# A change to a kernel

A Trainium2 kernel in raw Bass. Each change is traced through the code before it is run; then its result is given, and at the end why.

## The inputs

From the reference program:

~~~python
kernel_name = 'mk_adaln_ffn_d1_seqx_r4_26e5df'
_drawn_inputs = setup_inputs
def setup_inputs(seed: int=0):
    np.random.seed(seed)
    _w = jnp.asarray
    def _rec_inputs():
        import jax
        import jax.numpy as jnp
        _rk = jax.random.key(seed)
        x = -7.109e-05 + 0.9999 * jax.random.normal(jax.random.fold_in(_rk, 1), (128, 64, 1024), jnp.float32)
        _lenS = 64 - jax.random.randint(jax.random.fold_in(_rk, 7), (128,), 0, max(1, 64 // 4) + 1, jnp.int32)
        _lenS2 = 64 - jax.random.randint(jax.random.fold_in(_rk, 8), (128,), 0, max(1, 64 // 4) + 1, jnp.int32)
        itok_B_0_15 = jax.random.randint(jax.random.fold_in(_rk, 11), (128,), 0, 16, jnp.int32)
        return (x, itok_B_0_15)
    x, itok_B_0_15 = _rec_inputs()
    def _L0_cond_setup():
        import jax, jax.numpy as jnp
        import numpy as np
        B, C, T = (64, 64, 1024)
        S, D = (16, 64)
        key = jax.random.key(seed)
        k1, k2, k3 = jax.random.split(key, 3)
        x = jax.random.normal(k1, (B, C, T), dtype=jnp.float32)
        condition = jax.random.randint(k2, (B,), 0, S, dtype=jnp.int64)
        bound = float(np.sqrt(6.0 / C))
        weights = jax.random.uniform(k3, (S, C, D), dtype=jnp.float32, minval=-bound, maxval=bound)
        return {'x': x, 'condition': condition, 'weights': weights}
    _L0_cond_all = _L0_cond_setup()
    _L0_cond_in = {k: v for k, v in _L0_cond_all.items() if k in ('weights',)}
    del _L0_cond_all
    def _L0_ffn_setup():
        import jax, jax.numpy as jnp
        import numpy as np
        BATCH, TOK, DIM, OUT = (4, 512, 1024, 1024)
        E, R, TOP_K = (8, 16, 2)
        SCALING = 16.0 / R
        key = jax.random.key(seed)
        ks = jax.random.split(key, 6)
        return {'x': jax.random.normal(ks[0], (BATCH, TOK, DIM), dtype=jnp.float32), 'W_base': jax.random.normal(ks[1], (OUT, DIM), dtype=jnp.float32) / np.sqrt(DIM), 'b_base': jax.random.normal(ks[2], (OUT,), dtype=jnp.float32) * 0.01, 'W_gate': jax.random.normal(ks[3], (E, DIM), dtype=jnp.float32) * 0.01, 'A': jax.random.normal(ks[4], (E, R, DIM), dtype=jnp.float32) / np.sqrt(DIM), 'B': jax.random.normal(ks[5], (OUT, OUT // OUT * R * 0 + R), dtype=jnp.float32)[None].repeat(E, 0) * 0.0 + jax.random.normal(ks[5], (E, OUT, R), dtype=jnp.float32) * 0.02}
    _L0_ffn_all = _L0_ffn_setup()
    _L0_ffn_in = {k: v for k, v in _L0_ffn_all.items() if k in ('W_base', 'b_base', 'W_gate', 'A', 'B')}
    del _L0_ffn_all
    return {'x': x, 'itok_B_0_15': itok_B_0_15, 'L0_cond_weights': _L0_cond_in['weights'], 'L0_ffn_W_base': _L0_ffn_in['W_base'], 'L0_ffn_b_base': _L0_ffn_in['b_base'], 'L0_ffn_W_gate': _L0_ffn_in['W_gate'], 'L0_ffn_A': _L0_ffn_in['A'], 'L0_ffn_B': _L0_ffn_in['B']}
def setup_inputs(seed=0):
    import zlib
    import numpy as np
    out = dict(_drawn_inputs(seed))
    spreads = {}
    factors = {'L0_ffn_b_base': 8.0}
    for name, (base, spread) in spreads.items():
        noise = np.random.default_rng([zlib.crc32(name.encode()), seed]).standard_normal(out[name].shape)
        drawn = base * np.exp(spread * noise) if base else spread * noise
        out[name] = jnp.asarray(drawn.astype(out[name].dtype))
    for name, factor in factors.items():
        out[name] = (out[name] * factor).astype(out[name].dtype)
    return out
~~~

## The kernel

This version passes the check below. Parts that the changes do not touch are left out, as marked.

~~~python
from contextlib import ExitStack
import concourse.bass as bass
from concourse import mybir
F32 = mybir.dt.float32
F32R = mybir.dt.float32r
I32 = mybir.dt.int32
U32 = mybir.dt.uint32
BF16 = mybir.dt.bfloat16
ALU = mybir.AluOpType
ACT = mybir.ActivationFunctionType
P = 128
BANK = 512
BASE_COLS = [312, 448, 264]
L, Q, R = 0, 1, 2
B11, B21, B22, NT4, T1, T2, T3 = range(7)
A11, A12, A21, A22 = range(4)
WARM_UP = 10
def adaln_ffn(nc, x, x_t, cond, cond_w, w_t, b_t, b_base, out):
    ROWS, T = x.shape
    C, S, D = cond_w.shape
    ER, O = b_t.shape
    COLS = w_t.shape[1]
    HG = COLS - O
# ... lines 24 to 26 left out
    KT = T // P
    KH = KT // 2
    PAIRS = TILES // 2
    width = [n + HG * (c == L) for c, n in enumerate(BASE_COLS)]
# ... lines 31 to 34 left out
    NS = width[Q]
    assert C == D == P // 2 and ER == P and E == 8 and sum(BASE_COLS) == O and width[L] == NS <= BANK
    with ExitStack() as ctx:
        def sb(name, shape, dt=F32):
            return ctx.enter_context(nc.sbuf_tensor(name, shape, dt))
        def shared(name, other, shape):
            with nc.sbuf_tensor(name, shape, F32) as whole:
# ... lines 42 to 52 left out
        r_hi = sb("r_hi", [P, KT, width[R]], F32R)
        r_raw, r_lo = shared("r_raw", "r_lo", [P, KT, width[R]])
# ... lines 55 to 59 left out
        raw = [sb(f"raw{j}", [P, KH, P]) for j in range(4)]
        a_hi = [sb(f"a_hi{j}", [P, KH, P], F32R) for j in range(4)]
        a_lo = [sb(f"a_lo{j}", [P, KH, P], F32R) for j in range(4)]
# ... lines 63 to 67 left out
        z_sum, z_lo = zip(*[shared(f"z_sum{t}", f"z_lo{t}", [P, COLS]) for t in range(2)])
# ... lines 69 to 80 left out
        ps_1 = psum("ps_1")
        ps_6 = psum("ps_6")
        ps_5 = psum("ps_5")
        ps_r = psum("ps_r")
# ... lines 85 to 88 left out
        s2_hi, s2_lo, s2 = s_hi[S2_AT], s_lo[S2_AT], s_sum[S2_AT]
        s3_hi, s3_lo, s3 = s_hi[S3_AT], s_lo[S3_AT], s_sum[S3_AT]
        s1_hi, s1_lo, s1 = s_hi[S1_AT], s_lo[S1_AT], s_sum[S1_AT]
# ... lines 92 to 96 left out
        s_w_in = {g: [sem(f"w{g}_in{h}") for h in range(2)] for g in ("B11", "B21", "B12", "B22")}
# ... lines 98 to 106 left out
        s_r_lo = sem("r_lo_made")
        s_b_hi = sem("b_hi_made")
        s_b_lo = sem("b_lo_made")
        s_w0_hi = {g: sem(f"{g}_hi_made") for g in ("B11", "B21", "B12", "B22")}
        s_w0_lo = {g: sem(f"{g}_lo_made") for g in ("B11", "B21", "B12", "B22")}
        s_t_sum = {t: sem(f"T{t}_summed") for t in (1, 2, 3, 4)}
        s_t_hi = {t: sem(f"T{t}_hi_made") for t in (1, 2, 3, 4)}
        s_t_lo = {t: sem(f"T{t}_lo_made") for t in (1, 2, 3, 4)}
        s_raw_in = [sem(f"raw{j}_in") for j in range(4)]
        s_a_hi = [sem(f"a{j}_hi_ready") for j in range(4)]
        s_a_lo = [sem(f"a{j}_lo_ready") for j in range(4)]
        s_s_sum = {j: sem(f"S{j}_summed") for j in (1, 2, 3, 4)}
        s_s_hi = {j: sem(f"S{j}_hi_ready") for j in (1, 2, 3, 4)}
        s_s_lo = {j: sem(f"S{j}_lo_ready") for j in (1, 2, 3, 4)}
        s_p = {j: sem(f"P{j}_summed") for j in (1, 2, 3, 4, 5, 6, 7)}
        s_r_sum = [sem(f"zR{t}_summed") for t in range(2)]
        s_q_half = sem("pair0_zaQ_half")
        s_p1_out = sem("P1_copied")
        s_u2 = sem("P1_P6_added")
        s_u3 = sem("P1_P6_P7_added")
        s_z_sum = {(t, c): sem(f"z{t}{c}_added") for t, c in ((0, Q), (1, L), (1, Q))}
        s_z_hi = [[sem(f"z{t}{c}_hi_ready") for c in range(3)] for t in range(2)]
        s_z_lo = [[sem(f"z{t}{c}_lo_ready") for c in range(3)] for t in range(2)]
# ... lines 130 to 135 left out
        s_mixed = [[sem(f"mixed{t}{c}") for c in range(3)] for t in range(2)]
# ... lines 137 to 148 left out
        s_hwt_lo = sem("hwt_lo_ready")
# ... lines 150 to 152 left out
        def cols(c):
            return slice(at[c], at[c] + width[c])
# ... lines 155 to 160 left out
        def pairs(engine, first, step):
            first()
            with engine.Fori(2, PAIRS - 1) as p:
                step(p, False)
            step(PAIRS - 1, True)
        block = ctx.enter_context(nc.Block())
        @block.sync
        def _(sp):
            w_src = w_t.rearrange("(k p) n -> p k n", p=P)
            home = {"B11": (T1, 0, L), "B21": (NT4, 1, L), "B12": (T3, 0, Q), "B22": (T2, 1, Q)}
            def load_w(g):
                at_g, half, c = home[g]
                for h in range(2):
                    sp.dma_start(w_sum[:, at_g, ks(h), :],
                                 w_src[:, half * KH + 2 * h:half * KH + 2 * h + 2, cols(c)]).then_inc(s_w_in[g][h], 16)
            def load_r(j):
                sp.dma_start(r_raw[:, ks(j), :], w_src[:, ks(j), cols(R)]).then_inc(s_r_in[j], 16)
            def load_raw(p, j):
                tile, half = 2 * p + j // 2, j % 2
                src = x_t[tile] if isinstance(tile, int) else \
                    x_t[bass.ds(tile, 1)].rearrange("a p k r -> (a p) k r")
                sp.dma_start(raw[j][:], src[:, half * KH:(half + 1) * KH, :]).then_inc(s_raw_in[j], 16)
            def load_x(p, t):
                sp.dma_start(o_sb[t][:], x[bass.ds((2 * p + t) * P, P), :]).then_inc(s_x_in[t], 16)
            def store(p, t):
                sp.wait_ge(s_out[t][(Q, R)[t]], p + 1)
# ... lines 187 to 199 stand in the diff
            load_w("B12")
            load_w("B22")
            for j in (A11, A21, A22):
                sp.wait_ge(s_a_lo[j], 1)
                load_raw(1, j)
            for c in range(3):
                sp.dma_start(bias[:, at[c]:at[c] + BASE_COLS[c]],
                             b_base[:, base(c)].to_broadcast([P, BASE_COLS[c]])).then_inc(s_bias_in, 16)
            sp.dma_start(b_raw[:], b_t).then_inc(s_b_in, 16)
            load_x(0, 0)
            sp.wait_ge(s_a_lo[A12], 1)
            load_raw(1, A12)
            load_x(0, 1)
            def step(p, last, first=False):
# ... lines 214 to 220 stand in the diff
                if not last:
                    sp.wait_ge(s_a_lo[A21], p + 1)
                    load_raw(p + 1, A21)
                    sp.wait_ge(s_a_lo[A22], p + 1)
# ... lines 225 to 232 stand in the diff
                load_x(p, 1)
            pairs(sp, lambda: step(1, False, True), step)
            for t, c in ((0, L), (0, R), (0, Q), (1, L), (1, Q), (1, R)):
                sp.wait_ge(s_out[t][c], PAIRS)
                sp.dma_start(out[(TILES - 2 + t) * P:(TILES - 1 + t) * P, base(c)], o_sb[t][:, base(c)])\
                    .then_inc(s_stored[t], 16)
            sp.wait_ge(s_stored[0], 16 * (PAIRS + 2))
            sp.wait_ge(s_stored[1], 16 * (PAIRS + 2))
        @block.gpsimd
        def _(pool):
# ... lines 243 to 247 left out
            pool.wait_ge(s_mix_clear, 3)
            pool.affine_select(out=ident[:], in_=ident[:], compare_op=ALU.not_equal, fill=1.0, base=0,
                               pattern=[[-1, P]], channel_multiplier=1).then_inc(s_ident, 1)
            def a_rest(p, j):
# ... lines 252 to 258 stand in the diff
                pool.wait_ge(s_raw_in[A22], 16 * p + 16)
                if not early:
# ... lines 261 to 267 stand in the diff
                                   ALU.subtract).then_inc(s_s_sum[2], 1)
            def sum_s3(p, early=False):
                pool.wait_ge(s_raw_in[A11], 16 * p + 16)
                pool.wait_ge(s_raw_in[A21], 16 * p + 16)
                if not early:
# ... lines 273 to 279 stand in the diff
                for b in range(2):
                    c = pool.value_load(cond_sb[0:1, bass.ds(p * 4 + t * 2 + b, 1)], min_val=0, max_val=S - 1)
                    part = slice(b * C, (b + 1) * C)
                    if b == 1:
                        pool.wait_ge(s_mix_half[t], p + 1)
                    pool.tensor_copy(mix[t][part, :, b * D:(b + 1) * D],
# ... lines 286 to 292 stand in the diff
            for t in range(2):
                fetch_mix(0, t)
            def prepare(p):
                a_rest(p, A11)
                a_rest(p, A12)
                sum_s3(p)
                sum_s1(p)
                s_rest(p, 3, s3[:], s3_hi, s3_lo)
                sum_s2(p)
# ... lines 302 to 316 stand in the diff
                pool.wait_ge(s_mixed[0][Q], p)
                fetch_mix(p, 0)
                pool.wait_ge(s_mixed[1][R], p)
                fetch_mix(p, 1)
# ... lines 321 to 327 stand in the diff
            act.wait_ge(s_one, 1)
            act.activation(e[:], one[:, 0:1], ACT.Exp).then_inc(s_warm, 1)
            def a_top(p, j):
# ... lines 331 to 337 stand in the diff
                act.copy(r_hi[:, ks(j), :], r_raw[:, ks(j), :]).then_inc(s_r_hi, 1)
            def w_top(g, to, at_g, h):
                act.wait_ge(s_w_in[g][h], 16)
                act.copy(w_hi[:, to, ks(h), :], w_sum[:, at_g, ks(h), :]).then_inc(s_w0_hi[g], 1)
            def t_top(t, at_g):
                act.wait_ge(s_t_sum[t], 1)
                act.copy(w_hi[:, at_g], w_sum[:, at_g]).then_inc(s_t_hi[t], 1)
# ... lines 345 to 351 stand in the diff
                    act.wait_ge(s_out[1 - t][c], p + t)
                act.copy(ps_out[c][:, 0:width[c]], bias[:, cols(c)]).then_inc(s_seed[c], 1)
            def exps(i):
                act.wait_ge(s_top, i + 1)
                act.activation(e[:], top[:, 0:1], ACT.Exp, bias=top[:, 1:2], scale=-1.0).then_inc(s_e, 1)
            def hwt_top(i):
                act.wait_ge(s_hwt, i + 1)
# ... lines 359 to 378 stand in the diff
                w_top("B12", T3, T3, h)
            act.wait_ge(s_p[2], 1)
            z_top(0, L, ps_1[:, 0:NS])
            w_top("B22", B22, T2, 0)
            act.wait_ge(s_p[4], 1)
            z_top(1, L, ps_6[:, 0:NS])
            w_top("B22", B22, T2, 1)
# ... lines 386 to 388 left out
            seed(0, 0, L, True)
            seed(0, 0, R, True)
            seed(0, 0, Q, True)
            t_top(1, T1)
# ... lines 393 to 402 stand in the diff
            a_top(1, A12)
            act.wait_ge(s_p[5], 1)
            z_top(1, Q, ps_r[:, 0:NS])
# ... lines 406 to 448 stand in the diff
                act.wait_ge(s_p[1], p + 1)
                act.copy(z_sum[1][:, cols(L)], ps_1[:, 0:NS]).then_inc(s_p1_out, 1)
                hwt_top(2 * p - 1)
                act.wait_ge(s_p[6], p + 1)
                sum_top(p, 4, raw[A12][:], s2_hi)
                act.wait_ge(s_p[2], p + 1)
                z_top(0, L, ps_1[:, 0:NS])
                seed(p, 0, L)
                act.wait_ge(s_r_sum[0], p + 1)
                z_top(0, R, ps_r[:, 0:width[R]])
                seed(p, 0, R)
                seed(p, 0, Q)
                if not last:
                    a_top(p + 1, A11)
                exps(2 * p)
                if not last:
                    a_top(p + 1, A12)
                    sum_top(p + 1, 3, s3[:], s3_hi)
# ... lines 467 to 480 left out
                act.wait_ge(s_r_sum[1], p + 1)
# ... lines 482 to 488 left out
            act.wait_ge(s_r_sum[1], PAIRS)
            z_top(1, R, ps_r[:, 0:width[R]])
        @block.vector
        def _(dve):
# ... lines 493 to 495 left out
            def r_rest(j):
                dve.wait_ge(s_r_hi, j + 1)
                dve.tensor_tensor(r_lo[:, ks(j), :], r_raw[:, ks(j), :], as_f32(r_hi[:, ks(j), :]),
                                  ALU.subtract).then_inc(s_r_lo, 1)
            def w_rest(g, hi, lo, at_g, h):
                dve.wait_ge(s_w0_hi[g], h + 1)
                dve.tensor_tensor(w_target(lo)[:, ks(h), :], w_sum[:, at_g, ks(h), :],
                                  as_f32(w_hi[:, hi, ks(h), :]), ALU.subtract).then_inc(s_w0_lo[g], 1)
# ... lines 504 to 508 left out
            def t_rest(t, at_g):
                dve.wait_ge(s_t_hi[t], 1)
                dve.tensor_tensor(w_lo[:, at_g], w_sum[:, at_g], as_f32(w_hi[:, at_g]),
                                  ALU.subtract).then_inc(s_t_lo[t], 1)
            def z_rest(p, t, c, whole):
                dve.wait_ge(s_z_hi[t][c], p + 1)
                dve.tensor_tensor(z_lo[t][:, cols(c)], whole, as_f32(z_hi[t][:, cols(c)]),
                                  ALU.subtract).then_inc(s_z_lo[t][c], 1)
            def added_rest(p, t, c):
                z_rest(p, t, c, z_sum[t][:, cols(c)])
            def add(bank, other, to):
                return dve.tensor_tensor(to, bank[:, 0:NS], other, ALU.add)
            p1 = z_sum[1][:, cols(L)]
            u2 = z_sum[0][:, cols(Q)]
            u3 = z_sum[1][:, cols(Q)]
            def hwt_rest(i):
                dve.wait_ge(s_hwt_hi, i + 1)
                dve.tensor_tensor(hwt_lo[:], ps_hwt[:, 0:P], as_f32(hwt_hi[:]), ALU.subtract).then_inc(s_hwt_lo, 1)
            def output(p, t, c):
                dve.wait_ge(s_x_in[t], 16 * p + 16)
                dve.wait_ge(s_out_mm[t][c], p + 1)
                dve.tensor_tensor(o_sb[t][:, base(c)], ps_out[c][:, 0:BASE_COLS[c]], o_sb[t][:, base(c)],
                                  ALU.add).then_inc(s_out[t][c], 1)
            def rank_experts(p, t):
                i = 2 * p + t
                h, logits = ps_out[L][:, H_AT:L_AT], ps_out[L][:, L_AT:L_AT + E]
                dve.wait_ge(s_mixed[t][L], p + 1)
                dve.tensor_copy(h_sb[:, 0:ER // 2], h[:, 0:ER // 2]).then_inc(s_h, 1)
                dve.max(top[:], logits).then_inc(s_top, 1)
                dve.wait_ge(s_top, i + 1)
                dve.tensor_copy(h_sb[:, ER // 2:], h[:, ER // 2:]).then_inc(s_h, 1)
                dve.max_index(top_at[:], top[:], logits).then_inc(s_top_at, 1)
                dve.wait_ge(s_top_at, i + 1)
                for eq, j in ((eq0[:], 0), (ps_eq1, 1)):
                    dve.tensor_tensor(eq, ps_expert, top_at[:, j:j + 1].to_broadcast([P, E]),
                                      ALU.is_equal).then_inc(s_eq, 1)
            def weigh_experts(p, t):
                i = 2 * p + t
                dve.wait_ge(s_e, i + 1)
                dve.tensor_scalar(den[:], e[:], 1.0, None, ALU.add).then_inc(s_den, 1)
                dve.wait_ge(s_eq, 2 * i + 2)
                dve.scalar_tensor_tensor(ps_route, ps_eq1, e[:], eq0[:],
                                         ALU.mult, ALU.add).then_inc(s_route, 1)
                dve.wait_ge(s_den, i + 1)
                dve.reciprocal(e_inv[:], den[:]).then_inc(s_e_inv, 1)
                dve.wait_ge(s_h, 2 * i + 2)
                dve.wait_ge(s_route, i + 1)
                dve.wait_ge(s_e_inv, i + 1)
                dve.scalar_tensor_tensor(hw[:].rearrange("p (e r) -> p e r", e=E),
# ... lines 558 to 571 stand in the diff
            dve.tensor_tensor(table[:, :, 1, :], table_raw[:], as_f32(table[:, :, 0, :]),
                              ALU.subtract).then_inc(s_table_lo, 1)
            z_rest(0, 0, L, ps_1[:, 0:NS])
            w_rest("B22", B22, B22, T2, 0)
            z_rest(0, 1, L, ps_6[:, 0:NS])
            w_rest("B22", B22, B22, T2, 1)
            dve.wait_ge(s_iota, 1)
            dve.tensor_copy(ps_expert, expert[:]).then_inc(s_expert, 1)
            dve.wait_ge(s_w0_lo["B11"], 2)
            t_sum(1, T1, T3, T1)
            dve.wait_ge(s_w0_lo["B12"], 2)
            t_sum(3, T3, T2, T3)
            dve.wait_ge(s_expert, 1)
            rank_experts(0, 0)
            weigh_experts(0, 0)
            dve.wait_ge(s_b_hi, 1)
            dve.tensor_tensor(b_lo[:], b_raw[:], as_f32(b_hi[:]), ALU.subtract).then_inc(s_b_lo, 1)
            hwt_rest(0)
            z_rest(0, 0, Q, ps_5[:, 0:NS])
            output(0, 0, L)
            z_rest(0, 1, Q, ps_r[:, 0:NS])
            output(0, 0, R)
            output(0, 0, Q)
            dve.wait_ge(s_t_sum[1], 1)
            dve.wait_ge(s_t_sum[3], 1)
            dve.wait_ge(s_w0_lo["B22"], 2)
            t_sum(2, T2, T2, T1)
            rank_experts(0, 1)
            weigh_experts(0, 1)
            dve.wait_ge(s_t_sum[2], 1)
# ... lines 602 to 646 stand in the diff
                output(p - 1, 1, L)
                z_rest(p, 0, L, ps_1[:, 0:NS])
                output(p - 1, 1, Q)
                output(p - 1, 1, R)
                z_rest(p, 0, R, ps_r[:, 0:width[R]])
                rank_experts(p, 0)
                dve.wait_ge(s_p[7], p + 1)
# ... lines 654 to 660 stand in the diff
                add(ps_6, p1, p1).then_inc(s_z_sum[1, L], 1)
# ... lines 662 to 668 stand in the diff
                output(p, 0, R)
                rank_experts(p, 1)
                if last:
                    weigh_experts(p, 1)
                    output(p, 0, Q)
                    return
                z_rest(p, 1, R, ps_r[:, 0:width[R]])
                output(p, 0, Q)
                weigh_experts(p, 1)
            pairs(dve, first, step)
            hwt_rest(TILES - 1)
            z_rest(PAIRS - 1, 1, R, ps_r[:, 0:width[R]])
            for c in (L, Q, R):
                output(PAIRS - 1, 1, c)
        @block.tensor
        def _(pe):
            def product(bank, hi, lo, u_hi, u_lo, opens, closes, goes_on=False, halfway=None):
                for k in range(KH):
                    if k == KH // 2 and halfway:
                        halfway()
                    for q, (a, w) in enumerate(((hi, u_hi), (hi, u_lo), (lo, u_hi))):
                        mm = pe.matmul(bank[:, 0:w.shape[-1]], a[:, k, :], w[:, k, :],
# ... lines 691 to 693 left out
            def strassen(bank, hi, lo, g, opens, halfway=None):
                return product(bank, hi, lo, w_hi[:, g], w_lo[:, g], opens, True, not opens, halfway)
            def plain_r(bank, t, half, opens, closes):
                part = slice(half * KH, (half + 1) * KH)
                return product(bank, a_hi[2 * t + half], a_lo[2 * t + half], r_hi[:, part], r_lo[:, part],
                               opens, closes)
            def mix_chunk(p, t, c):
                pe.wait_ge(s_z_lo[t][c], p + 1)
                pe.wait_ge(s_mix[t], p + 1)
                pe.wait_ge(s_seed[c], 2 * p + t + 1)
                for q, (m, z) in enumerate(((0, z_hi), (0, z_lo), (1, z_hi))):
                    mm = pe.matmul(ps_out[c][:, 0:width[c]], mix[t][:, m, :], z[t][:, cols(c)],
                                   start=False, stop=(q == 2), skip_group_check=True)
                mm.then_inc(s_mixed[t][c], 1)
            def turn_hw(i):
                pe.wait_ge(s_hw, i + 1)
                pe.transpose(ps_hwt[:, 0:P], hw[:], ident[:]).then_inc(s_hwt, 1)
            def lora(t, c):
                for q, (h, b) in enumerate(((hwt_hi, b_hi), (hwt_hi, b_lo), (hwt_lo, b_hi))):
                    mm = pe.matmul(ps_out[c][:, 0:BASE_COLS[c]], h[:], b[:, base(c)], start=False,
                                   stop=(q == 2), skip_group_check=True)
                mm.then_inc(s_out_mm[t][c], 1)
# ... lines 716 to 732 stand in the diff
                              "B12": (w_hi[:, T3], w_hi[:, T2]), "B22": (w_hi[:, B22], w_lo[:, B22])}[g]
                a = 2 * t + half
                for k in range(KH):
                    if k == KH // 2 and halfway:
                        halfway()
                    if k % 2 == 0:
                        pe.wait_ge(s_w0_lo[g], k // 2 + 1)
                    for q, (u, v) in enumerate(((a_hi, u_hi), (a_hi, u_lo), (a_lo, u_hi))):
                        mm = pe.matmul(bank[:, 0:NS], u[a][:, k, :], v[:, k, :],
# ... lines 742 to 753 stand in the diff
            first_q(ps_5, 0, 0, "B12").then_inc(s_q_half, 1)
            pe.wait_ge(s_z_lo[0][R], 1)
            first_q(ps_r, 1, 0, "B12").then_inc(s_p[7], 1)
            mix_chunk(0, 0, L)
            first_q(ps_5, 0, 1, "B22").then_inc(s_p[3], 1)
            mix_chunk(0, 0, R)
            pe.wait_ge(s_ident, 1)
            first_q(ps_r, 1, 1, "B22", lambda: turn_hw(0)).then_inc(s_p[5], 1)
            pe.wait_ge(s_b_lo, 1)
            pe.wait_ge(s_hwt_lo, 1)
            lora(0, L)
            lora(0, R)
            mix_chunk(0, 0, Q)
            lora(0, Q)
# ... lines 768 to 823 stand in the diff
                lora(1, L)
                lora(1, Q)
                lora(1, R)
# ... lines 827 to 843 stand in the diff
                lora(0, R)
                pe.wait_ge(s_a_lo[A21], p + 1)
                plain_r(ps_r, 1, 0, True, False)
                mix_chunk(p, 1, L)
                if not last:
                    plain_r(ps_r, 1, 1, False, True).then_inc(s_r_sum[1], 1)
                mix_chunk(p, 0, Q)
                lora(0, Q)
            pairs(pe, first, step)
            p = PAIRS - 1
            plain_r(ps_r, 1, 1, False, True).then_inc(s_r_sum[1], 1)
            turn_hw(2 * p + 1)
            mix_chunk(p, 1, Q)
            pe.wait_ge(s_hwt_lo, 2 * p + 2)
            lora(1, L)
            lora(1, Q)
            mix_chunk(p, 1, R)
# ... lines 861 to 890 left out
~~~

## The check

Each version is built for the chip and then run in the instruction-level simulator with its race detector on. The run must end, and the outputs must be finite and agree with the reference within bounds. A version can fail by a data race, a semaphore race, a deadlock, NaN or inf, wrong values, a read of memory that it has not written, or a refusal by the build. The simulator fills memory that was never written with NaN and refuses most reads of bytes that still belong to an earlier tile. The race detector takes semaphore waits and drains, with what follows from them, as order. Queue order serves between TensorE's matmuls and transposes, except in the row-tile case below; on another engine it does not order a compute instruction's write after an earlier compute instruction's read, whatever the distance. It also counts as data races, when nothing orders them, two engines on one PSUM bank and 32-partition quadrant, reads included; two matmuls from different row tiles of one tiling mode into one bank and quadrant; and two Pool instructions in which different Q7 cores both read or both write the same 16 partitions, the cores being counted from each operand's start partition. A wait on an engine's compute instruction covers its earlier compute instructions. Most reads of SBUF or PSUM bytes last written under another tensor's name are refused, padding included.

## Change 1, to the kernel above

~~~diff
--- before.py
+++ after.py
@@ -187,13 +187,13 @@
                 sp.dma_start(out[bass.ds((2 * p + t) * P, P), :], o_sb[t][:]).then_inc(s_stored[t], 16)
             load_raw(0, A11)
             load_r(0)
+            load_raw(0, A21)
             load_r(1)
+            load_w("B11")
             load_raw(0, A12)
+            load_raw(0, A22)
             load_r(2)
             load_r(3)
-            load_raw(0, A21)
-            load_raw(0, A22)
-            load_w("B11")
             load_w("B21")
             for b in range(2):
                 sp.dma_start(table_raw[b * C:(b + 1) * C], cond_w).then_inc(s_table_in, 16)
@@ -214,7 +214,7 @@
                 if first:
                     sp.wait_ge(s_a_lo[A11], 2)
                 elif not last:
-                    sp.wait_ge(s_s_sum[2], p)
+                    sp.wait_ge(s_s_sum[2], p - 1)
                 if not last:
                     load_raw(p + 1, A11)
                 store(p - 1, 0)
@@ -225,8 +225,11 @@
                     load_raw(p + 1, A22)
                 sp.wait_ge(s_stored[0], 16 * p)
                 load_x(p, 0)
+                if first:
+                    sp.wait_ge(s_a_lo[A12], 2)
+                elif not last:
+                    sp.wait_ge(s_s_lo[4], p - 1)
                 if not last:
-                    sp.wait_ge(s_s_lo[4], p)
                     load_raw(p + 1, A12)
                 store(p - 1, 1)
                 sp.wait_ge(s_stored[1], 16 * p)
@@ -252,7 +255,7 @@
                 pool.wait_ge(s_a_hi[j], p + 1)
                 pool.tensor_tensor(a_lo[j][:], raw[j][:], as_f32(a_hi[j][:]), ALU.subtract).then_inc(s_a_lo[j], 1)
             def s_rest(p, j, whole, hi, lo):
-                pool.wait_ge(s_s_hi[j], p)
+                pool.wait_ge(s_s_hi[j], p - 1)
                 pool.tensor_tensor(lo[:], whole, as_f32(hi[:]), ALU.subtract).then_inc(s_s_lo[j], 1)
             def sum_s1(p, early=False):
                 pool.wait_ge(s_raw_in[A21], 16 * p + 16)
@@ -261,7 +264,7 @@
                     pool.wait_ge(s_p[5], p)
                 pool.tensor_tensor(s1[:], raw[A21][:], raw[A22][:], ALU.add).then_inc(s_s_sum[1], 1)
             def sum_s2(p, early=False):
-                pool.wait_ge(s_s_sum[1], p)
+                pool.wait_ge(s_s_sum[1], p - 1)
                 if not early:
                     pool.wait_ge(s_p[3], p)
                 pool.tensor_tensor(s2[:], s1[:], raw[A11][:],
@@ -273,7 +276,7 @@
                     pool.wait_ge(s_p[7], p)
                 pool.tensor_tensor(s3[:], raw[A11][:], raw[A21][:], ALU.subtract).then_inc(s_s_sum[3], 1)
             def sum_s4(p):
-                pool.wait_ge(s_s_sum[2], p)
+                pool.wait_ge(s_s_sum[2], p - 1)
                 pool.wait_ge(s_a_lo[A12], p + 1)
                 pool.tensor_tensor(raw[A12][:], raw[A12][:], s2[:], ALU.subtract).then_inc(s_s_sum[4], 1)
             def fetch_mix(p, t):
@@ -286,7 +289,7 @@
                                      table[part, bass.ds(c, 1), :, :].rearrange("p a h d -> p (a h) d"))\
                         .then_inc((s_mix_half, s_mix)[b][t], 1)
                 pool.wait_ge(s_mix[t], p + 1)
-            for j in (A11, A12, A21, A22):
+            for j in (A11, A21, A12, A22):
                 a_rest(0, j)
             pool.wait_ge(s_cond_in, 16)
             pool.wait_ge(s_table_lo, 1)
@@ -302,15 +305,24 @@
                 sum_s4(p)
                 s_rest(p, 2, s2[:], s2_hi, s2_lo)
                 s_rest(p, 1, s1[:], s1_hi, s1_lo)
-            sum_s3(1, True)
-            sum_s1(1, True)
-            sum_s2(1, True)
             a_rest(1, A11)
             a_rest(1, A12)
-            sum_s4(1)
-            s_rest(1, 3, s3[:], s3_hi, s3_lo)
-            s_rest(1, 1, s1[:], s1_hi, s1_lo)
-            s_rest(1, 2, s2[:], s2_hi, s2_lo)
+            a_rest(1, A21)
+            a_rest(1, A22)
+            def first():
+                pool.wait_ge(s_mixed[0][Q], 1)
+                fetch_mix(1, 0)
+                pool.wait_ge(s_mixed[1][R], 1)
+                fetch_mix(1, 1)
+                sum_s3(2, True)
+                sum_s1(2, True)
+                sum_s2(2, True)
+                a_rest(2, A11)
+                a_rest(2, A12)
+                sum_s4(2)
+                s_rest(2, 3, s3[:], s3_hi, s3_lo)
+                s_rest(2, 2, s2[:], s2_hi, s2_lo)
+                s_rest(2, 1, s1[:], s1_hi, s1_lo)
             def step(p, last):
                 a_rest(p, A21)
                 a_rest(p, A22)
@@ -321,7 +333,7 @@
                 s_rest(p, 4, raw[A12][:], s2_hi, s2_lo)
                 if not last:
                     prepare(p + 1)
-            pairs(pool, lambda: step(1, False), step)
+            pairs(pool, first, step)
         @block.scalar
         def _(act):
             act.dma_start(cond_sb[:], cond).then_inc(s_cond_in, 16)
@@ -331,7 +343,7 @@
                 act.wait_ge(s_raw_in[j], 16 * p + 16)
                 act.copy(a_hi[j][:], raw[j][:]).then_inc(s_a_hi[j], 1)
             def sum_top(p, j, whole, hi):
-                act.wait_ge(s_s_sum[j], p)
+                act.wait_ge(s_s_sum[j], p - 1)
                 act.copy(hi[:], whole).then_inc(s_s_hi[j], 1)
             def r_top(j):
                 act.wait_ge(s_r_in[j], 16)
@@ -345,7 +357,7 @@
             def z_top(t, c, whole):
                 act.copy(z_hi[t][:, cols(c)], whole).then_inc(s_z_hi[t][c], 1)
             def added_top(p, t, c):
-                act.wait_ge(s_z_sum[t, c], p)
+                act.wait_ge(s_z_sum[t, c], p - 1)
                 z_top(t, c, z_sum[t][:, cols(c)])
             def seed(p, t, c, first=False):
                 if not first:
@@ -359,20 +371,20 @@
                 act.copy(hwt_hi[:], ps_hwt[:, 0:P]).then_inc(s_hwt_hi, 1)
             a_top(0, A11)
             r_top(0)
+            a_top(0, A21)
             r_top(1)
+            for h in range(2):
+                w_top("B11", B11, T1, h)
             a_top(0, A12)
+            a_top(0, A22)
             r_top(2)
             r_top(3)
-            a_top(0, A21)
-            a_top(0, A22)
+            for h in range(2):
+                w_top("B21", B21, NT4, h)
             act.wait_ge(s_r_sum[0], 1)
             z_top(0, R, ps_r[:, 0:width[R]])
-            for h in range(2):
-                w_top("B11", B11, T1, h)
             act.wait_ge(s_r_sum[1], 1)
             z_top(1, R, ps_5[:, 0:width[R]])
-            for h in range(2):
-                w_top("B21", B21, NT4, h)
             act.wait_ge(s_table_in, 32)
             act.copy(table[:, :, 0, :], table_raw[:]).then_inc(s_table_hi, 1)
             for h in range(2):
@@ -393,10 +405,8 @@
             exps(0)
             act.wait_ge(s_b_in, 16)
             act.copy(b_hi[:], b_raw[:]).then_inc(s_b_hi, 1)
-            sum_top(1, 3, s3[:], s3_hi)
             act.wait_ge(s_q_half, 1)
             a_top(1, A11)
-            sum_top(1, 1, s1[:], s1_hi)
             hwt_top(0)
             act.wait_ge(s_p[3], 1)
             z_top(0, Q, ps_5[:, 0:NS])
@@ -406,43 +416,42 @@
             seed(0, 1, L)
             seed(0, 1, R)
             seed(0, 1, Q)
-            sum_top(1, 2, s2[:], s2_hi)
             act.wait_ge(s_p[7], 1)
             a_top(1, A21)
             a_top(1, A22)
             exps(1)
             def first():
-                act.wait_ge(s_p[1], 2)
-                act.copy(z_sum[1][:, cols(L)], ps_1[:, 0:NS]).then_inc(s_p1_out, 1)
-                t_top(2, T2)
-                hwt_top(1)
-                t_top(3, T3)
                 act.wait_ge(s_p[2], 2)
                 z_top(0, L, ps_1[:, 0:NS])
+                hwt_top(1)
                 t_top(4, NT4)
                 seed(1, 0, L)
+                seed(1, 0, Q)
+                seed(1, 0, R)
+                act.wait_ge(s_p[7], 2)
+                t_top(2, T2)
+                exps(2)
+                act.wait_ge(s_p[3], 2)
+                z_top(0, Q, ps_6[:, 0:NS])
+                t_top(3, T3)
                 act.wait_ge(s_r_sum[0], 2)
                 z_top(0, R, ps_r[:, 0:width[R]])
-                seed(1, 0, Q)
-                seed(1, 0, R)
-                act.wait_ge(s_p[6], 2)
-                sum_top(1, 4, raw[A12][:], s2_hi)
+                hwt_top(2)
                 a_top(2, A11)
-                exps(2)
                 a_top(2, A12)
-                added_top(1, 1, Q)
+                act.wait_ge(s_p[5], 2)
+                z_top(1, Q, ps_5[:, 0:NS])
                 sum_top(2, 3, s3[:], s3_hi)
+                sum_top(2, 2, s2[:], s2_hi)
                 sum_top(2, 1, s1[:], s1_hi)
-                added_top(1, 1, L)
-                hwt_top(2)
-                added_top(1, 0, Q)
                 seed(1, 1, L)
-                sum_top(2, 2, s2[:], s2_hi)
-                exps(3)
+                act.wait_ge(s_p[4], 2)
+                z_top(1, L, ps_1[:, 0:NS])
+                seed(1, 1, R)
+                seed(1, 1, Q)
                 act.wait_ge(s_r_sum[1], 2)
                 z_top(1, R, ps_r[:, 0:width[R]])
-                seed(1, 1, R)
-                seed(1, 1, Q)
+                exps(3)
                 a_top(2, A21)
                 a_top(2, A22)
             def step(p, last):
@@ -558,14 +567,16 @@
                                          h_sb[:].rearrange("p (e r) -> p e r", e=E), e_inv[:],
                                          ps_route.unsqueeze(2).to_broadcast([P, E, RANK]),
                                          ALU.mult, ALU.mult).then_inc(s_hw, 1)
-            for j in range(4):
+            for j in range(2):
                 r_rest(j)
             for h in range(2):
                 w_rest("B11", B11, B11, T1, h)
+            for j in range(2, 4):
+                r_rest(j)
+            for h in range(2):
+                w_rest("B21", B21, B21, NT4, h)
             z_rest(0, 0, R, ps_r[:, 0:width[R]])
             z_rest(0, 1, R, ps_5[:, 0:width[R]])
-            for h in range(2):
-                w_rest("B21", B21, B21, NT4, h)
             for h in range(2):
                 w_rest("B12", T3, None, T3, h)
             dve.wait_ge(s_table_hi, 1)
@@ -602,45 +613,30 @@
             dve.wait_ge(s_w0_lo["B21"], 2)
             t_sum(4, NT4, NT4, T2)
             def first():
+                t_rest(1, T1)
+                z_rest(1, 0, L, ps_1[:, 0:NS])
                 hwt_rest(1)
-                z_rest(1, 0, L, ps_1[:, 0:NS])
-                output(0, 1, L)
+                for c in (L, Q, R):
+                    output(0, 1, c)
+                rank_experts(1, 0)
+                weigh_experts(1, 0)
+                z_rest(1, 0, Q, ps_6[:, 0:NS])
                 dve.wait_ge(s_t_sum[4], 1)
                 t_rest(2, T2)
-                output(0, 1, Q)
-                output(0, 1, R)
-                t_rest(1, T1)
                 z_rest(1, 0, R, ps_r[:, 0:width[R]])
+                hwt_rest(2)
                 dve.wait_ge(s_t_sum[3], 1)
                 t_rest(3, T3)
-                rank_experts(1, 0)
-                dve.wait_ge(s_p1_out, 1)
-                dve.wait_ge(s_p[6], 2)
-                add(ps_6, p1, u2).then_inc(s_u2, 1)
-                weigh_experts(1, 0)
+                z_rest(1, 1, Q, ps_5[:, 0:NS])
+                for c in (L, R, Q):
+                    output(1, 0, c)
                 t_rest(4, NT4)
-                dve.wait_ge(s_p[7], 2)
-                add(ps_6, p1, u3).then_inc(s_u3, 1)
-                dve.wait_ge(s_p[5], 2)
-                dve.wait_ge(s_u3, 1)
-                add(ps_5, u3, u3).then_inc(s_z_sum[1, Q], 1)
-                added_rest(1, 1, Q)
-                dve.wait_ge(s_p[4], 2)
-                add(ps_6, p1, p1).then_inc(s_z_sum[1, L], 1)
-                added_rest(1, 1, L)
-                hwt_rest(2)
-                dve.wait_ge(s_p[3], 2)
-                dve.wait_ge(s_u2, 1)
-                add(ps_5, u2, u2).then_inc(s_z_sum[0, Q], 1)
-                output(1, 0, L)
-                added_rest(1, 0, Q)
-                output(1, 0, R)
+                z_rest(1, 1, L, ps_1[:, 0:NS])
+                z_rest(1, 1, R, ps_r[:, 0:width[R]])
                 rank_experts(1, 1)
-                z_rest(1, 1, R, ps_r[:, 0:width[R]])
-                output(1, 0, Q)
                 weigh_experts(1, 1)
             def step(p, last):
-                dve.wait_ge(s_p1_out, p)
+                dve.wait_ge(s_p1_out, p - 1)
                 dve.wait_ge(s_p[6], p + 1)
                 add(ps_6, p1, u2).then_inc(s_u2, 1)
                 hwt_rest(2 * p - 1)
@@ -654,7 +650,7 @@
                 add(ps_6, p1, u3).then_inc(s_u3, 1)
                 weigh_experts(p, 0)
                 dve.wait_ge(s_p[5], p + 1)
-                dve.wait_ge(s_u3, p)
+                dve.wait_ge(s_u3, p - 1)
                 add(ps_5, u3, u3).then_inc(s_z_sum[1, Q], 1)
                 added_rest(p, 1, Q)
                 dve.wait_ge(s_p[4], p + 1)
@@ -662,7 +658,7 @@
                 added_rest(p, 1, L)
                 hwt_rest(2 * p)
                 dve.wait_ge(s_p[3], p + 1)
-                dve.wait_ge(s_u2, p)
+                dve.wait_ge(s_u2, p - 1)
                 add(ps_5, u2, u2).then_inc(s_z_sum[0, Q], 1)
                 output(p, 0, L)
                 added_rest(p, 0, Q)
@@ -716,17 +712,17 @@
             pe.wait_ge(s_zeros, 1)
             for j in range(WARM_UP):
                 pe.matmul(ps_out[j % 3][:], zeros[:, 0:P], zeros[:], start=True, stop=True).then_inc(s_opened, 1)
-            def first_r(bank, t, half):
-                pe.wait_ge(s_a_lo[2 * t + half], 1)
-                for j in range(2):
-                    piece = 2 * half + j
-                    if t == 0:
-                        pe.wait_ge(s_r_lo, piece + 1)
-                    for k in range(2 * j, 2 * j + 2):
-                        a, w = 2 * t + half, half * KH + k
-                        for q, (u, v) in enumerate(((a_hi, r_hi), (a_hi, r_lo), (a_lo, r_hi))):
-                            mm = pe.matmul(bank[:, 0:width[R]], u[a][:, k, :], v[:, w, :],
-                                           start=(w == 0 and q == 0), stop=(w == KT - 1 and q == 2))
+            def first_r(bank, t, piece):
+                half, j = piece // 2, piece % 2
+                if j == 0:
+                    pe.wait_ge(s_a_lo[2 * t + half], 1)
+                if t == 0:
+                    pe.wait_ge(s_r_lo, piece + 1)
+                for k in range(2 * j, 2 * j + 2):
+                    a, w = 2 * t + half, half * KH + k
+                    for q, (u, v) in enumerate(((a_hi, r_hi), (a_hi, r_lo), (a_lo, r_hi))):
+                        mm = pe.matmul(bank[:, 0:width[R]], u[a][:, k, :], v[:, w, :],
+                                       start=(w == 0 and q == 0), stop=(w == KT - 1 and q == 2))
                 return mm
             def first_q(bank, t, half, g, halfway=None):
                 u_hi, u_lo = {"B11": (w_hi[:, B11], w_lo[:, B11]), "B21": (w_hi[:, B21], w_lo[:, B21]),
@@ -742,12 +738,15 @@
                                        start=(half == 0 and k == 0 and q == 0),
                                        stop=(half == 1 and k == KH - 1 and q == 2))
                 return mm
-            first_r(ps_r, 0, 0)
-            first_r(ps_r, 0, 1).then_inc(s_r_sum[0], 1)
-            first_r(ps_5, 1, 0)
-            first_r(ps_5, 1, 1).then_inc(s_r_sum[1], 1)
+            for piece in range(2):
+                first_r(ps_r, 0, piece)
+                first_r(ps_5, 1, piece)
             first_q(ps_1, 0, 0, "B11").then_inc(s_p[1], 1)
             first_q(ps_6, 1, 0, "B11").then_inc(s_p[6], 1)
+            first_r(ps_r, 0, 2)
+            first_r(ps_5, 1, 2)
+            first_r(ps_r, 0, 3).then_inc(s_r_sum[0], 1)
+            first_r(ps_5, 1, 3).then_inc(s_r_sum[1], 1)
             first_q(ps_1, 0, 1, "B21").then_inc(s_p[2], 1)
             first_q(ps_6, 1, 1, "B21").then_inc(s_p[4], 1)
             pe.wait_ge(s_z_lo[1][R], 1)
@@ -768,56 +767,47 @@
             mix_chunk(0, 1, L)
             def first():
                 pe.wait_ge(s_a_lo[A11], 2)
-                strassen(ps_1, a_hi[A11], a_lo[A11], B11, True).then_inc(s_p[1], 1)
+                first_q(ps_1, 0, 0, "B11").then_inc(s_p[1], 1)
                 mix_chunk(0, 1, Q)
                 mix_chunk(0, 1, R)
-                pe.wait_ge(s_p1_out, 1)
                 pe.wait_ge(s_a_lo[A12], 2)
-                strassen(ps_1, a_hi[A12], a_lo[A12], B21, False).then_inc(s_p[2], 1)
+                first_q(ps_1, 0, 1, "B21").then_inc(s_p[2], 1)
                 turn_hw(1)
+                first_q(ps_6, 0, 0, "B12")
+                pe.wait_ge(s_hwt_lo, 2)
+                for c in (L, Q, R):
+                    lora(1, c)
+                pe.wait_ge(s_a_lo[A21], 2)
+                first_q(ps_5, 1, 0, "B12").then_inc(s_p[7], 1)
+                mix_chunk(1, 0, L)
+                first_q(ps_6, 0, 1, "B22").then_inc(s_p[3], 1)
                 plain_r(ps_r, 0, 0, True, False)
-                pe.wait_ge(s_hwt_lo, 2)
-                lora(1, L)
-                lora(1, Q)
-                lora(1, R)
                 plain_r(ps_r, 0, 1, False, True).then_inc(s_r_sum[0], 1)
-                mix_chunk(1, 0, L)
-                pe.wait_ge(s_t_lo[2], 1)
-                pe.wait_ge(s_s_lo[2], 1)
-                strassen(ps_6, s2_hi, s2_lo, T2, True).then_inc(s_p[6], 1)
+                turn_hw(2)
+                mix_chunk(1, 0, Q)
+                pe.wait_ge(s_a_lo[A22], 2)
+                first_q(ps_5, 1, 1, "B22").then_inc(s_p[5], 1)
                 mix_chunk(1, 0, R)
-                pe.wait_ge(s_t_lo[1], 1)
-                pe.wait_ge(s_s_lo[1], 1)
-                strassen(ps_5, s1_hi, s1_lo, T1, True).then_inc(s_p[5], 1)
-                pe.wait_ge(s_t_lo[3], 1)
-                pe.wait_ge(s_s_lo[3], 1)
-                pe.wait_ge(s_u2, 1)
-                strassen(ps_6, s3_hi, s3_lo, T3, False).then_inc(s_p[7], 1)
-                pe.wait_ge(s_a_lo[A21], 2)
+                pe.wait_ge(s_hwt_lo, 3)
+                for c in (L, R, Q):
+                    lora(0, c)
+                first_q(ps_1, 1, 0, "B11").then_inc(s_p[6], 1)
+                first_q(ps_1, 1, 1, "B21").then_inc(s_p[4], 1)
+                pe.wait_ge(s_z_lo[0][R], 2)
                 plain_r(ps_r, 1, 0, True, False)
-                pe.wait_ge(s_t_lo[4], 1)
-                pe.wait_ge(s_a_lo[A22], 2)
-                pe.wait_ge(s_u3, 1)
-                strassen(ps_6, a_hi[A22], a_lo[A22], NT4, False).then_inc(s_p[4], 1)
-                pe.wait_ge(s_s_lo[4], 1)
-                pe.wait_ge(s_z_sum[1, Q], 1)
-                strassen(ps_5, s2_hi, s2_lo, B22, False, lambda: turn_hw(2)).then_inc(s_p[3], 1)
-                pe.wait_ge(s_hwt_lo, 3)
-                lora(0, L)
-                lora(0, R)
                 plain_r(ps_r, 1, 1, False, True).then_inc(s_r_sum[1], 1)
                 mix_chunk(1, 1, L)
-                mix_chunk(1, 0, Q)
-                lora(0, Q)
+                for t in (1, 2, 3, 4):
+                    pe.wait_ge(s_t_lo[t], 1)
             def step(p, last):
                 pe.wait_ge(s_a_lo[A11], p + 1)
                 strassen(ps_1, a_hi[A11], a_lo[A11], B11, True).then_inc(s_p[1], 1)
                 mix_chunk(p - 1, 1, Q)
                 mix_chunk(p - 1, 1, R)
-                pe.wait_ge(s_s_lo[2], p)
+                pe.wait_ge(s_s_lo[2], p - 1)
                 strassen(ps_6, s2_hi, s2_lo, T2, True).then_inc(s_p[6], 1)
                 turn_hw(2 * p - 1)
-                pe.wait_ge(s_p1_out, p)
+                pe.wait_ge(s_p1_out, p - 1)
                 pe.wait_ge(s_a_lo[A12], p + 1)
                 strassen(ps_1, a_hi[A12], a_lo[A12], B21, False).then_inc(s_p[2], 1)
                 pe.wait_ge(s_hwt_lo, 2 * p)
@@ -827,17 +817,17 @@
                 plain_r(ps_r, 0, 0, True, False)
                 plain_r(ps_r, 0, 1, False, True).then_inc(s_r_sum[0], 1)
                 mix_chunk(p, 0, L)
-                pe.wait_ge(s_s_lo[3], p)
-                pe.wait_ge(s_u2, p)
+                pe.wait_ge(s_s_lo[3], p - 1)
+                pe.wait_ge(s_u2, p - 1)
                 strassen(ps_6, s3_hi, s3_lo, T3, False).then_inc(s_p[7], 1)
-                pe.wait_ge(s_s_lo[1], p)
+                pe.wait_ge(s_s_lo[1], p - 1)
                 strassen(ps_5, s1_hi, s1_lo, T1, True).then_inc(s_p[5], 1)
                 mix_chunk(p, 0, R)
                 pe.wait_ge(s_a_lo[A22], p + 1)
-                pe.wait_ge(s_u3, p)
+                pe.wait_ge(s_u3, p - 1)
                 strassen(ps_6, a_hi[A22], a_lo[A22], NT4, False).then_inc(s_p[4], 1)
-                pe.wait_ge(s_s_lo[4], p)
-                pe.wait_ge(s_z_sum[1, Q], p)
+                pe.wait_ge(s_s_lo[4], p - 1)
+                pe.wait_ge(s_z_sum[1, Q], p - 1)
                 strassen(ps_5, s2_hi, s2_lo, B22, False, lambda: turn_hw(2 * p)).then_inc(s_p[3], 1)
                 pe.wait_ge(s_hwt_lo, 2 * p + 1)
                 lora(0, L)
~~~

### Trace

1. Hunks in order.
- SP prologue: `load_raw(0, A21)`, `load_w("B11")` and `load_raw(0, A22)` move forward.
- SP `step`: the A11 reload waits on `s_s_sum[2]` at `p - 1`. The A12 reload waits on `s_a_lo[A12]` at 2 when first, else on `s_s_lo[4]` at `p - 1`.
- Pool: `s_rest`, `sum_s2` and `sum_s4` wait one lower. The first `a_rest` order changes. The pair 1 sums go, and a new `first()` makes the pair 2 sums.
- ACT: `sum_top` and `added_top` wait one lower. The prologue and `first()` are reordered, with z read from ps_1, ps_6, ps_5 and ps_r.
- DVE: the prologue is reordered, pair 1 has no adds, and the thresholds for u2, u3 and P1 drop by one.
- PE: `first_r` goes by piece, pair 1 uses `first_q` instead of `strassen`, and the step thresholds drop by one.

2. Prologue. Do the loads and their consumers still meet? The SP order A11, r0, A21, r1, B11, A12, A22, r2, r3, B21 matches ACT's order. PE piece 0 for t=0 waits `s_a_lo[A11]` at 1 and `s_r_lo` at 1; t=1 waits `s_a_lo[A21]`. Pool now makes A11, A21, A12, A22. `first_q(ps_1, 0, 0, "B11")` waits `s_w0_lo["B11"]`, and DVE makes that after two `r_rest` calls. PE then takes pieces 2 and 3, after `r_rest(2)` and `r_rest(3)`. The ps_r and ps_5 groups are interleaved but sit in different banks, so neither opening clears the other's bits. This closes.

3. Counts. Strassen sums now begin at pair 2. `s_s_sum[j]`, `s_s_hi[j]`, `s_s_lo[j]`, `s_u2`, `s_u3`, `s_p1_out` and `s_z_sum` reach 1 in pair 2 and p - 1 in pair p. The `s_p` semaphores still gain one each in pair 1: PE's `first()` increments 1, 2, 7, 3, 5, 6 and 4. `s_p[j] >= p + 1` stays right at p=2 (3) and p=31 (32).

4. Bank reuse in pair 1. Is ps_1 free for `first_q(ps_1, 0, 0, "B11")`? `mix_chunk(0, 0, L)` waited `s_z_lo[0][L]` at 1, which follows both readers. ps_6 is covered by `mix_chunk(0, 1, L)`, ps_5 by `mix_chunk(0, 0, Q)`, and ps_r by `mix_chunk(0, 1, Q)` in `first()`. The second use of ps_1, for row tile 1, comes after `mix_chunk(1, 0, L)` and its wait on `s_z_lo[0][L]` at 2. The second `plain_r` has `pe.wait_ge(s_z_lo[0][R], 2)`.

5. Weights. B12 lives in `w_hi[:, T3]` and `w_hi[:, T2]`. Do `t_top(2, T2)` and `t_top(3, T3)` overwrite it too soon? Both follow `act.wait_ge(s_p[7], 2)`, which is the last B12 product, and PE order covers the ps_6 one. `t_rest(2, T2)` keeps the wait on `s_t_sum[4]`, and `t_rest(3, T3)` keeps `s_t_sum[3]`. For `t_rest(1, T1)`, the read of T1 in `t_sum(2, ...)` is covered by the earlier `dve.wait_ge(s_t_sum[2], 1)`. PE waits all four `s_t_lo` before the Strassen steps.

6. Deadlock through pair 1. ACT waits `s_p[2]` at 2, which PE reaches after A11 and A12. `hwt_top(1)` needs `turn_hw(1)`, which is issued next. `lora(1, c)` lets DVE output pair 0's t=1, and that frees `seed(1, 0, c)`. `s_p[7]` comes before `mix_chunk(1, 0, L)`. `exps(2)` follows DVE `rank_experts(1, 0)`, and `turn_hw(2)` follows `weigh_experts(1, 0)`. `seed(1, 1, L)` needs `output(1, 0, L)`, and `lora(0, L)` precedes it. ACT `a_top(2, A11)` needs `s_raw_in[A11]` at 48, and SP issues that load after `s_a_lo[A11]` at 2. No cycle appears.

7. Operand overwrites. `a_top(2, A11)` writes `a_hi[A11]`. The last PE readers are the `plain_r(ps_r, 0, ...)` products, covered by `act.wait_ge(s_r_sum[0], 2)`. For A21, `s_r_sum[1]` at 2 precedes the copy. `hwt_hi` and `hwt_lo` are ordered by `turn_hw(i)` after the previous `lora` calls. These close.

8. Raw buffer A11, by trips. At SP step 1, `s_a_lo[A11]` at 2 guards `load_raw(2, A11)`. Pair 1 makes no sums, so its readers `a_top(1, A11)` and `a_rest(1, A11)` are both covered.
At SP step 2, `first` is false and `last` is false (64 tiles, 32 pairs). The branch is `sp.wait_ge(s_s_sum[2], p - 1)`, that is >= 1, then `load_raw(3, A11)`. Who increments `s_s_sum[2]` to 1? `sum_s2(2, True)` in Pool's `first()`. The order there is `sum_s3(2, True)`, `sum_s1(2, True)`, `sum_s2(2, True)`, and only then `a_rest(2, A11)`, which reads `raw[A11]`. The increment therefore comes before that read.

9. Does anything else hold SP back? After `load_raw(2, A11)` SP waits on pair 0's `s_out`, on `s_a_lo[A21]`, `s_a_lo[A22]` and `s_a_lo[A12]` at 2, and on `s_stored` at 16. None implies `s_a_lo[A11]` at 3 or `s_a_hi[A11]` at 3. Does Pool reach `sum_s2(2)` only after ACT's copy? Its waits there are `s_mixed[0][Q]` and `s_mixed[1][R]` at 1, `s_mix_half` and `s_mix` at 2, the raw loads at 48, and `s_s_sum[1]` at 1. None depends on ACT's `a_top(2, A11)`, which stands behind `s_r_sum[0]` at 2 and `hwt_top(2)`. So the DMA write of pair 3's A11 is unordered with both the ACT read and the Pool read of pair 2's A11.

10. A middle trip, p=5. `prepare(5)` runs `a_rest(5, A11)` before the sums, so `s_s_sum[2]` at 4 covers the reads. At p=31 there is no reload. Only p=2 is open, because the early order moved to pair 2 while the special `s_a_lo` guard stayed at step 1.

11. A12 at step 2: `s_s_lo[4]` at 1 comes from `s_rest(2, 4, ...)` in Pool's step 2, after `a_rest(2, A12)` and `sum_s4(2)`. That closes. A21 and A22 wait `s_a_lo` at 3 at step 2, after the pair 2 sums in Pool order; closed.

12. Weighing. The prologue, banks, weights and counts hold on the printed lines, and no deadlock shows. The allocations of the s buffers are left out and carry no weight. The unordered overwrite of `raw[A11]` in step 2 exists on every schedule, since no wait chain links the two sides. Wrong values could follow from it, but a detector working from wait order should report the race first. The forecast is a data race.

Verdict before the run: it fails with a data race (chance of passing: 4 in 100).

### Result

The version failed with a data race.

~~~text
RaceCondition: Single-core race (core 0)
READ(raw0) without proper synchronization with prior op WRITE(raw0) that updates raw0_in to 64, but this READ only waited on raw0_in >= 48. The prior op is SDMA packets on HWDGE queue of SP (qSPDynamicHW) engines 0,1,2,3,4,5,6,7,8,9,10,11,12,13,14,15 (#36 on engine 0).
Prior Instruction I-116 :  SP DMACopy out=[dt.float32@raw0_set:[[512, 128], [1, 512]], R64[SP_bcreg0_lo:SP_bcreg0_hi]] in=[dt.float32@in_x_t_set:R[SP_tmp_114][[1024, 128], [1, 512]], R64[SP_bcreg0_lo:SP_bcreg0_hi]] queue=qSPDynamicHW mode=Copy oob_is_err=True cce_op=AluOpType.bypass single_packet=False ant_dge_precooked=True  update:S[raw0_in]+=16
Current Instruction I-732 : ACT TensorCopy wait:S[raw0_in]>=48 out=[dt.float32r@a_hi0_set:[[512, 128], [1, 512]]] in=[dt.float32@raw0_set:[[512, 128], [1, 512]]]  update:S[a0_hi_ready]++1
~~~

## Trying a fix

Steps 8 and 9 found it: at step 2 `s_s_sum[2]` at 1 precedes pair 2's `a_rest(2, A11)`. In the message, I-732 is `a_top(2, A11)` waiting `raw0_in` at 48, and I-116 is `load_raw(3, A11)`, raising it to 64. SP needs `s_a_lo[A11]` at `p + 1`.

~~~diff
--- before.py
+++ after.py
@@ -216,4 +216,5 @@
                 elif not last:
                     sp.wait_ge(s_s_sum[2], p - 1)
+                    sp.wait_ge(s_a_lo[A11], p + 1)
                 if not last:
                     load_raw(p + 1, A11)
~~~

At SP step 2 the new wait is for 3, which follows ACT's copy and Pool's subtraction; the three sums precede that subtraction on Pool. Later trips already had the order. Pair 2's raw loads are all issued in SP step 1, so no cycle shows. The next `s_a_lo[A11]` increment needs the guarded load. A12, A21 and A22 hold. What remains is a hidden fault around the left-out allocations or the reordered pair 1. Chance of passing: 85 in 100.

The patched version passed the check.

The pass confirms that waiting for `s_a_lo[A11]` at `p + 1` orders the reload for the checker; the patched version was not run on a chip. This cures the fault, and the early sums stay. The overlap of pair 3's A11 load with pair 2's A11 split that it removes is the race itself. In later trips the new wait adds no order, because `prepare` runs `a_rest` before `sum_s2`. Peeling SP's step 2 and guarding it alone would by the same reasoning also mend the order (not run).

## Why change 1 failed

The rule that decides the case comes from the code and the message: the waits before a reload must together order it after every compute reader of the old data. The kernel before the change also summed early, but for pair 1, and `sp.wait_ge(s_a_lo[A11], 2)` guarded that reload at the first step. Its step 2 waited for `s_s_sum[2]` at 2, raised in `prepare(2)` after `a_rest(2, A11)`.

A chip would be exposed as well: the Trainium skill's architecture overview says engines synchronise only through semaphores, so pair 3's data can replace pair 2's before the copy (not run).

The trace in hindsight. The forecast of a data race was right. Steps 8 and 9 decided the case, and they hold: the first found the early increment, and the second showed that no other SP or Pool wait implies ACT's copy. Step 10's claim that only p = 2 is open recounts correctly: `prepare(3)` raises `s_s_sum[2]` to 2 after `a_rest(3, A11)`, and p = 31 reloads nothing. The pass of the patched version settles, for the checker, the doubts weighed in steps 2 to 7 and 11 on banks, weights, counts and deadlock. The Pool read that step 9 also named is not in the message, and the added wait orders it too. Step 12 set the left-out allocations aside.

To carry over. When an early-ordered first trip moves from one loop index to the next, check that the special guard on the buffer's reload moves with it. For each reload, check that the increments its waits count, taken together and with what they imply, follow every reader of the buffer on that trip, on all engines.
